# A change to a kernel

A Trainium2 kernel in raw Bass. Each change is traced through the code before it is run; then its result is given, and at the end why.

## The inputs

From the reference program:

~~~python
kernel_name = 'mk_decoder_postln_d1_seqx_r2_d645f7'
~~~

The reference program's inputs, by name, type and shape:

~~~text
x: float32 [32, 100, 512]
ctx_1024: float32 [32, 722, 512]
L0_attn_Wq: float32 [512, 512]
L0_attn_Wk: float32 [512, 512]
L0_attn_Wv: float32 [512, 512]
L0_attn_Wo: float32 [512, 512]
L0_attn_bo: float32 [512]
L0_attn_w: float32 [16]
L0_attn_v: float32 [16]
L0_xattn_Wq: float32 [512, 512]
L0_xattn_bq: float32 [512]
L0_xattn_Wk: float32 [512, 512]
L0_xattn_bk: float32 [512]
L0_xattn_Wv: float32 [512, 512]
L0_xattn_bv: float32 [512]
L0_xattn_Wo: float32 [512, 512]
L0_xattn_bo: float32 [512]
L0_ffn_w_gate: int32 [1536, 512]
L0_ffn_w_up: int32 [1536, 512]
L0_ffn_w_down: int32 [512, 1536]
~~~

## The kernel

This version passes the check below. Parts that the changes do not touch are left out, as marked.

~~~python
from contextlib import ExitStack
import math
import concourse.bass as bass
from concourse import mybir
B, T, S, D, H = 32, 100, 722, 512, 16
HD = D // H
F = 1536
P = 128
KD = D // P
KF = F // P
N = B * T
GT = 640
NG = N // GT
TT = GT // P
HALF = GT // 2
HALF_P = P // 2
QUADS = H // 4
# ... lines 18 to 31 left out
def wait(eng, sem, value):
    if isinstance(value, int) and value <= 0:
        return
    eng.wait_ge(sem, value)
# ... lines 36 to 40 left out
def col(base, width):
    return slice(base, base + width) if isinstance(base, int) else bass.ds(base, width)
def products(pe, out, terms, chunks, lhs, rhs):
    last = None
    for k in range(chunks):
        for n, (a, b) in enumerate(terms):
            last = pe.matmul(out, lhs(a, k), rhs(b, k),
                             start=(k == 0 and n == 0), stop=(k == chunks - 1 and n == len(terms) - 1))
    return last
SPLIT = ((0, 0), (0, 1), (1, 0))
class Split:
    def __init__(self, sb, name, shape):
        self.parts = [sb(name + "_high", shape, F32R), sb(name + "_low", shape, F32R)]
    def __getitem__(self, part):
        return self.parts[part]
def split_weights(raws, targets, staging, sem_loaded, sem_high, sem_low, present=0):
# ... lines 57 to 59 left out
    def load(sp, which=every):
        for n in which:
            wait(sp, sem_high, KD * (n - 1))
            wait(sp, sem_low, KD * (n - 1))
            sp.dma_start(staging[n % 2], raws[n]).then_inc(sem_loaded[n % 2], 16)
    def high(act, which=every, chunks=range(KD)):
        for n in which:
            for k in chunks:
                wait(act, sem_loaded[n % 2], loaded(n))
                act.activation(targets[n][0][:, k, :], staging[n % 2][:, k, :], ACT.Copy).then_inc(sem_high, 1)
    def low(dve, which=every, chunks=range(KD)):
        for n in which:
            for k in chunks:
                wait(dve, sem_high, KD * n + k + 1)
                wait(dve, sem_loaded[n % 2], loaded(n))
# ... lines 75 to 81 stand in the diff
    UNITS = 2 * HALVES + TT
    TOTAL = NG * UNITS
# ... lines 84 to 87 left out
    BLOCKS = P // 32
# ... lines 89 to 92 left out
    with ExitStack() as ctx, ExitStack() as of_attention, ExitStack() as of_units, ExitStack() as of_outputs:
        def sb(name, shape, dt=F32):
            return of_attention.enter_context(nc.sbuf_tensor("A_" + name, shape, dt))
        def right(held, name, shape, dt=F32):
            return held.enter_context(nc.sbuf_tensor(name, shape, dt, side="right"))
        def unit_sb(name, shape, dt=F32):
            return right(of_units, "A_" + name, shape, dt)
        def out_sb(name, shape, dt=F32):
            return right(of_outputs, "C_" + name, shape, dt)
        def psum(name):
            return ctx.enter_context(nc.psum_tensor("A_" + name, [P, 512], F32))
# ... lines 104 to 107 left out
        W = [Split(unit_sb, n, [P, KD, D]) for n in ("wq", "wk", "wv")]
# ... lines 109 to 111 left out
        qk_out = [[unit_sb(f"{n}_out{h}", [P, KD, HALF]) for h in range(2)] for n in "qk"]
# ... lines 113 to 119 left out
        vs = [sb(f"v{i}", [T, D]) for i in range(3)]
        e = [sb(f"e{i}", [P, H, P]) for i in range(2)]
        turned = sb("turned", [P, BLOCKS, H, 32])
        pT = [wv_raw[:, :, :].rearrange("p k n -> p (k n)").rearrange("p (a h r) -> p a h r", a=BLOCKS, r=32),
              sb("pT", [P, BLOCKS, H, 32])]
        neg_max = sb("neg_max", [T, 2, H])
        rowsum, inv = sb("rowsum", [T, 2, HH]), sb("inv", [T, 2, HH])
        oo = [sb(f"o{i}", [P, QUADS, T]) for i in range(2)]
        ps_s = ctx.enter_context(nc.psum_tensor("A_ps_s", [P, 4, 512], F32))
# ... lines 129 to 136 left out
        w_high, w_low, rows_loaded = sem("A_w_high"), sem("A_w_low"), sem("A_rows_loaded")
# ... lines 138 to 146 stand in the diff
        turn_done, pv_done, o_done = (sem("A_" + n) for n in ("turn_done", "pv_done", "o_done"))
        moved, diag_done, cleared = sem("A_moved"), sem("A_diag_done"), sem("A_cleared")
        o_stored = [sem("A_o_stored0"), sem("A_o_stored1")]
        a_freed, b_freed = sem("A_freed"), sem("B_freed")
        ARGS = 2 + H
        def block_of(r):
            h = 0 if r < HALVES else 1
            r -= 0 if h == 0 else HALVES + 2
            return r // KD, r % KD, h
        def units_before(s):
            return min(TOTAL, BEFORE + -(-TOTAL * s // B))
        def slot(s, i):
            first, last = units_before(s), units_before(s + 1)
            return range(min(first + i, last), min(first + i + 1, last) if i < 3 else last)
# ... lines 161 to 166 stand in the diff
            assert units_before(s) > last_unit(s)
            assert units_before(s + 1) > UNITS * g + V_UNIT[r // P]
        bo_b, bq_c = out_sb("bo_b", [P, D]), out_sb("bq_c", [P, KD])
        oraw, os = out_sb("oraw", [P, KD, GT]), Split(out_sb, "o", [P, KD, GT])
# ... lines 171 to 173 left out
        mv = [out_sb(f"mv{i}", [P, 2]) for i in range(2)]
# ... lines 175 to 185 stand in the diff
        ctx0 = Split(lambda n, shape, dt: nc.alloc_sbuf_tensor_at(n, shape, dt, offset=ctx_at + (n[-3:] == "low") * 4 * KD * S),
                     "D_ctx0", [P, KD, S])
        ctx0_raw = [staging[k // 2][:, :, :].rearrange("p k n -> p (k n)")[:, k % 2 * S:(k % 2 + 1) * S] for k in range(KD)]
# ... lines 189 to 205 left out
        assert KD <= NG - 1
        with nc.Block() as block:
            c_load, c_high, c_low = split_weights([r.rearrange("(k p) n -> p k n", p=P) for r in raws], norm_w + cross,
                                                  [t[:, :, :] for t in staging], w_loaded_c, w_high_c, w_low_c, present=2)
# ... lines 210 to 216 stand in the diff
                        sp.wait_ge(first_low, KD)
                    sp.dma_start(xraw[:, :, :], x_cols[:, :, col(g * GT, GT)]).then_inc(x_loaded, 16)
                def store_unit(u):
                    g, r = divmod(u, UNITS)
                    if r in V_UNIT:
# ... lines 222 to 239 stand in the diff
                    sp.wait_ge(v_stored[n % V_RING], 16 * (n // V_RING + 1))
                    sp.dma_start(vs[b % 3][:, :], v_d[col(b * T, T), :]).then_inc(v_loaded[b % 3], 16)
                def move(b):
                    sp.wait_ge(turn_done, 2 * (b + 1))
                    wait(sp, pv_done, b - 1)
                    if b == 0:
                        sp.wait_ge(cleared, 4)
                    for d in range(1, BLOCKS):
                        for a in range(d, BLOCKS):
                            j = a - d
                            sp.dma_start(pT[b % 2][32 * j:32 * (j + 1), a, :, :],
# ... lines 251 to 257 stand in the diff
                      .then_inc(o_loaded, 16)
                def load_x1(g):
                    wait(sp, r_done, TT * g)
                    sp.dma_start(xb[:, :, :], x[col(g * GT, GT), :].rearrange("(i p) n -> p i n", p=P))\
# ... lines 262 to 271 left out
                def load_ints(g):
                    for j, w in enumerate((w_gate, w_up, w_down)):
                        wait(sp, biggest_done, 3 * (g - 1) + j + 1)
                        if j < 2:
                            src, dst = w[col(g * P, P), :], ints[j][:, :]
                        else:
                            src = w[col(g * (KF // KD * P), KF // KD * P), :].rearrange("(a p) n -> p a n", p=P)
                            dst = ints[j][:, :].rearrange("p (a n) -> p a n", n=D)
# ... lines 280 to 301 left out
                def first_outputs(i):
                    sp.dma_start(oraw[:, :, i * P:(i + 1) * P],
                                 o_d.rearrange("(k p) t -> p k t", p=P)[:, :, i * P:(i + 1) * P]).then_inc(o_loaded, 16)
# ... lines 305 to 307 left out
                for s in range(B + 3):
# ... lines 309 to 311 left out
                    while asked < B and (asked <= s or asked == s + 1 and s > 0 and last_unit(asked) < units_before(s - 1)):
                        load_qk(asked)
                        asked += 1
# ... lines 315 to 318 left out
                    if s >= 4:
# ... lines 320 to 330 stand in the diff
                        first_outputs(0)
# ... lines 332 to 335 left out
                    if s == LAST_UNITS + 3:
                        sp.dma_start(bo_b[:, :], bo.rearrange("(a n) -> a n", a=1).broadcast_to([P, D]))\
                          .then_inc(b_loaded, 16)
                        sp.dma_start(bq_c[:, :], bq).then_inc(b_loaded, 16)
# ... lines 340 to 371 left out
            def _(pool):
# ... lines 373 to 377 left out
                def split_x(g, k):
                    if k == 0:
                        wait(pool, unit_done, UNITS * (g - 1))
                        pool.wait_ge(x_loaded, 16 * g)
                    pool.tensor_copy(xs[g % 2][0][:, k, :], xraw[:, k, :]).then_inc(x_high, 1)
                    pool.wait_ge(x_high, 2 + KD * (g - 1) + k)
                    pool.tensor_tensor(xs[g % 2][1][:, k, :], xraw[:, k, :], xs[g % 2][0][:, k, :].bitcast(F32),
                                       ALU.subtract).then_inc(x_low, 1)
# ... lines 386 to 390 left out
                def copy_diagonal(b, splits):
# ... lines 392 to 395 left out
                    for a in range(BLOCKS):
                        rows = slice(32 * a, 32 * (a + 1))
                        pool.tensor_copy(pT[b % 2][rows, a, :, :], turned[rows, a, :, :]).then_inc(diag_done, 1)
                    pool.wait_ge(diag_done, BLOCKS * (b + 1))
                def add_bias(g, i):
                    if i == 0:
# ... lines 402 to 407 stand in the diff
                pool.tensor_copy(xs[0][0][:, :, second], xraw[:, :, second]).then_inc(x_high, 1)
# ... lines 409 to 424 stand in the diff
                    if s >= 2:
# ... lines 426 to 429 left out
                    for g in range(2, NG):
# ... lines 431 to 451 left out
            def _(act):
                def high_w(n, k):
# ... lines 454 to 460 left out
                    act.activation(W[n][0][:, k, :], raw[:, k, :], ACT.Copy).then_inc(w_high, 1)
# ... lines 462 to 468 left out
                def take_unit(u):
                    g, r = divmod(u, UNITS)
                    act.wait_ge(unit_done, u + 1)
                    if r in V_UNIT:
                        n = TT * g + V_UNIT.index(r)
                        wait(act, v_stored[n % V_RING], 16 * (n // V_RING))
# ... lines 475 to 482 stand in the diff
                    wait(act, inv_done, 2 * (b - 1) + half + 1)
# ... lines 484 to 488 left out
                def take_result(b):
                    act.wait_ge(pv_done, b + 1)
                    wait(act, o_stored[b % 2], 16 * (b // 2))
                    act.activation(oo[b % 2][:, :, :], ps_o[:, :].rearrange("p (m t) -> p m t", m=QUADS)[:, :, 0:T],
                                   ACT.Copy).then_inc(o_done, 1)
                def high_o(g, i):
# ... lines 495 to 497 left out
                    act.activation(os[0][:, :, cols], oraw[:, :, cols], ACT.Copy).then_inc(o_high, 1)
# ... lines 499 to 727 left out
            def _(pe):
                def unit(u):
# ... lines 730 to 738 left out
                    if r in V_UNIT:
                        i = V_UNIT.index(r)
                        pe.wait_ge(w_low, 3 * KD)
                        products(pe, out[:, 0:D], SPLIT, KD,
                                 lambda a, k: x[a][:, k, i * P:(i + 1) * P],
                                 lambda a, k: W[2][a][:, k, :]).then_inc(unit_done, 1)
                        return
                    which, m, h = block_of(r)
                    pe.wait_ge(w_low, KD * which + m + 1 if which == 0 else 2 * KD)
                    products(pe, out[:, 0:HALF], SPLIT, KD,
# ... lines 749 to 755 stand in the diff
                            r = slice(HD * j, HD * (j + 1))
                            last = pe.matmul(ps_s[0:T, j, m * T:(m + 1) * T], qs[b % 2][r, m, :], ks[b % 2][r, m, :],
                                             start=True, stop=True, tile_position=(HD * j, 0))
                    last.then_inc(s_done, 1)
                def weighted_sum(b):
# ... lines 761 to 764 left out
                    for bank in range(QUADS):
                        for m in range(4):
                            c = (4 * m + bank) * HD
                            last = pe.matmul(ps_o[HD * m:HD * (m + 1), bank * P:(bank + 1) * P], vs[b % 3][:, c:c + HD],
                                             pT[b % 2][0:T, :, 4 * bank + m, :], start=True, stop=True, tile_position=(0, HD * m))
                    last.then_inc(pv_done, 1)
# ... lines 771 to 830 left out
def phase_cross_and_feed_forward(nc, sem, passed, ctxT, cq_d, held, bk, bv, o_d, x1_d, wo, bo, w_gate, w_up, w_down, biggest, out):
    ST = -(-S // P)
    LAST = S - (ST - 1) * P
    PARTS = 3
    PART = -(-S // PARTS)
    BANK_HALF = 256
    HALVES = ((0, 362), (362, S))
    PAIRS = H // 2
    KU = 2 * QUADS
# ... lines 840 to 845 stand in the diff
    QUERY_STEP = (2, 4, 6, 7)
# ... lines 847 to 855 left out
    with ExitStack() as ctx:
        W, ident, minus_half, biggest1, biggest_all, inexact, ctx0, q_stored = held
        every_weight = 2 * 2 * KD * D * 4
        one_ctx = 2 * KD * S * 4
        low = nc.sbuf_base - every_weight
        class Region:
            def __init__(self, start, end):
                self.at, self.end = start, end
            def __call__(self, name, shape, dt=F32):
                held = nc.alloc_sbuf_tensor_at(name, shape, dt, offset=self.at)
                self.at += -(-4 * math.prod(shape[1:]) // 32) * 32
                assert self.at <= self.end
                return held
        rest_size = 104512
        rest_at = (nc.sbuf_usable_end - rest_size) // 32 * 32
        inputs = Region(nc.sbuf_base, rest_at)
        even_at, odd_at = inputs.at, inputs.at + one_ctx
        inputs.at = odd_at
# ... lines 874 to 879 stand in the diff
        qs = rest("D_queries", [P, QUADS, BLOCKS, 32])
        vs = [rest("D_values0", [P, ST, D]), None]
        e = [rest(f"D_e{i}", [P, 2, ST * P]) for i in range(2)]
        turned = [rest(f"D_turned{i}", [P, BLOCKS, 4, RUN]) for i in range(2)]
        vs[1] = rest("D_values1", [P, ST, D])
        pT = [rest(f"D_pT{i}", [P, BLOCKS, 4, RUN]) for i in range(2)]
        oo = [rest(f"D_o{i}", [P, QUADS, T]) for i in range(2)]
# ... lines 887 to 906 left out
        first, odd = Region(low, even_at), Region(odd_at, raw_at)
# ... lines 908 to 920 left out
        with ExitStack() as of_attention:
            ps_s = of_attention.enter_context(nc.psum_tensor("D_ps_s", [P, 4 * PARTS * BANK_HALF], F32))
        of_head = ps_s[:, :].rearrange("p (h a c) -> p h a c", h=4, a=PARTS)
        def psum(name):
            return ctx.enter_context(nc.psum_tensor(name, [P, 512], F32))
# ... lines 926 to 929 left out
        ps_d, ps_y = psum("E_ps_d"), psum("E_ps_y")
# ... lines 931 to 936 stand in the diff
        left_bank = sem("D_left_bank")
# ... lines 938 to 944 left out
        def moved_count(quad):
# ... lines 946 to 957 stand in the diff
            for k in range(KD):
                if b > 0:
                    piece_at.setdefault(PAIRS * (b - 2) + PIECE_STEP[k], []).append((b, k))
        for s in unit_at:
            unit_at[s].sort()
        every_step = range(FIRST, STEPS + SUM_AFTER)
        turn, unit_count, before = {}, {}, []
        for s in every_step:
            for item in ([("o", sum_at[s], 0)] if sum_at.get(s, TAIL) < TAIL else []) + unit_at.get(s, []):
                turn[item] = len(before)
                before.append(item)
                if item[0] != "o":
                    unit_count[item] = len(unit_count) + 1
        def bank(*item):
            return ps_p[0] if item[0] == "o" and item[1] >= TAIL else ps_p[turn[item] % 2]
# ... lines 973 to 979 stand in the diff
                return
            kind, b, n = before[turn[item] - 2]
# ... lines 982 to 988 stand in the diff
        int_loaded = [sem(f"E_int_loaded{i}") for i in range(SLOTS)]
# ... lines 990 to 1024 left out
        def place(t, n):
            return t[n][:, :].rearrange("p (k n) -> p k n", n=FC if n < 2 * KD else D)
        with nc.Block() as block:
            @block.sync
            def _(sp):
                c_rows = ctxT.rearrange("b (k p) t -> b p k t", p=P)
                o_rows = o_d.rearrange("(m p) t -> p m t", p=P)
                q_rows = cq_d.rearrange("(m p) t -> p m t", p=P)
# ... lines 1033 to 1038 stand in the diff
                def store(b):
                    sp.wait_ge(o_done, QUADS * (b + 1))
                    sp.dma_start(o_rows[:, :, col(b * T, T)], oo[b % 2][:, :, :]).then_inc(stored[b % 2], 16)
# ... lines 1042 to 1050 left out
                def load_o(g):
                    if later(g):
                        sp.wait_ge(o_low, split_before(g))
                    sp.dma_start(oraw[:, :, :], eo_rows[:, :, col(g * GT, GT)]).then_inc(o_loaded, 16)
# ... lines 1055 to 1061 left out
                def store_out(g, i):
                    n = TT * g + i
                    sp.wait_ge(normed["b"], n + 1)
                    dst = out.rearrange("(t p) n -> t p n", p=P)
# ... lines 1066 to 1068 left out
                def load_first_outputs():
                    sp.wait_ge(u_done, max(unit_count[i] for i in unit_count if i[1] == B - 2))
                    sp.wait_ge(c_low, KD * B)
                    sp.dma_start(wo_raw[:, :, :], wo.rearrange("(k p) n -> p k n", p=P)).then_inc(wo_loaded, 16)
                    for par in range(2):
                        sp.wait_ge(stored[par], 16 * (GT * 2 // T // 2 + 1))
                    sp.dma_start(acts_raw[:, :, :], eo_rows[:, :, 0:GT]).then_inc(o_loaded, 16)
                def load_weights(n):
                    wait(sp, int_done, n - SLOTS + 1)
                    sp.dma_start(place(w_int, n), piece(n)).then_inc(int_loaded[n % SLOTS], 16)
# ... lines 1079 to 1082 left out
                sp.wait_ge(q_stored, 64 * NG)
# ... lines 1084 to 1089 stand in the diff
                        move(QUADS * b - 1)
# ... lines 1091 to 1094 left out
                    if b > 0:
# ... lines 1096 to 1101 stand in the diff
                        load_ctx(b + 2, 3)
                    move(QUADS * b + 2)
                last = QUADS * B - 1
                move(last - 4)
                sp.dma_start(bo_b[:, :], bo.rearrange("(a n) -> a n", a=1).broadcast_to([P, D])).then_inc(bo_loaded, 16)
                for i in range(TT):
                    sp.dma_start(first_x1[i][:, :], x1_d[col(i * P, P), :]).then_inc(x1_loaded[i % 2], 16)
# ... lines 1109 to 1111 left out
                sp.wait_ge(u_done, len(unit_count))
# ... lines 1113 to 1140 left out
            def _(pool):
# ... lines 1142 to 1151 left out
                def split_piece(b, k):
                    if k == 0:
                        wait(pool, u_done, max((unit_count[i] for i in unit_count if i[1] == b - 2), default=0))
                    wait_apart(pool, c_loaded[k % 2], 32 * (b - 1) + 16 * (k // 2) + 16, passed)
                    pool.tensor_copy(cs[b % 2][0][:, k, :], craw[k % 2][:, :]).then_inc(c_high, 1)
# ... lines 1157 to 1162 stand in the diff
                        pool.wait_ge(x1_loaded[i % 2], 16 * slot_count(g, i) + 16)
# ... lines 1164 to 1172 left out
                def low_h(g):
                    for u in range(HU):
# ... lines 1175 to 1182 left out
                        pool.tensor_tensor(hs[1][:, c, cols], gated[u % 2][:, :], hs[0][:, c, cols].bitcast(F32),
                                           ALU.subtract).then_inc(hl_done, 1)
                def low_of(target, source, sem_high, k, sem_low):
                    pool.wait_ge(sem_high, k + 1)
                    pool.tensor_tensor(target[1][:, k, :], source[:, k, :], target[0][:, k, :].bitcast(F32),
                                       ALU.subtract).then_inc(sem_low, 1)
                def body(g):
                    low_h(g)
                    for i in range(TT):
# ... lines 1192 to 1203 stand in the diff
                for s in range(-PAIRS, MAIN):
                    if s >= 0:
                        normalise_first(s)
                    if s in queries_at:
# ... lines 1208 to 1213 stand in the diff
                pool.wait_ge(bo_loaded, 16)
# ... lines 1215 to 1232 left out
            def _(act):
                def take_keys(b, u):
                    m, (first, end) = u // 2, HALVES[u % 2]
                    act.wait_ge(u_done, unit_count["k", b, u])
                    wait(act, s_done, QUADS * (b - 1) + m + 1)
                    act.activation(ks[:, m, first:end], bank("k", b, u)[:, 0:end - first], ACT.Identity,
                                   bias=bk_c[:, m:m + 1]).then_inc(k_done, 1)
                def take_values(b, i):
                    rows = P if i < ST - 1 else LAST
                    act.wait_ge(u_done, unit_count["v", b, i])
# ... lines 1243 to 1248 stand in the diff
                    act.activation(e[n // 2 % 2][:, n % 2, 0:PARTS * PART].rearrange("p (a c) -> p a c", a=PARTS),
                                   parts_of(n), ACT.Exp, bias=neg_max[:, n % 4:n % 4 + 1],
                                   accum_out=rowsum[:, n % 4:n % 4 + 1]).then_inc(exp_done, 1)
                def normalise_second(s):
                    act.wait_ge(inv_done, 2 * s + 2)
                    head = e[s % 2][:, 1, 0:S]
                    act.activation(head, head, ACT.Copy, scale=inv[:, 2 * (s % 2) + 1:2 * (s % 2) + 2])\
                       .then_inc(norm_done[1], 1)
                def move_diagonal(s):
# ... lines 1258 to 1260 left out
                    for a in ((0, 2), (1, 3))[s % 2]:
                        rows = slice(32 * a, 32 * (a + 1))
                        act.dma_start(pT[quad % 2][rows, a, :, :], turned[quad % 2][rows, a, :, :])\
# ... lines 1264 to 1270 stand in the diff
                        move_diagonal(s)
# ... lines 1272 to 1362 left out
            def _(dve):
# ... lines 1364 to 1380 left out
                def take_result(quad):
                    b, m = quad // QUADS, quad % QUADS
                    dve.wait_ge(pv_done, quad + 1)
                    if m == 0:
# ... lines 1385 to 1395 stand in the diff
                    maximum(2 * s)
                    maximum(2 * s + 1)
                def rest_of_step(s):
                    if s in sum_at:
                        take_result(sum_at[s])
# ... lines 1401 to 1405 left out
                def step(s):
# ... lines 1407 to 1506 left out
            def _(pe):
                def keys_unit(b, u):
                    m, (first, end) = u // 2, HALVES[u % 2]
                    if u == 0:
                        pe.wait_ge(c_low, KD * (b + 1))
                    wait_bank(pe, "k", b, u)
                    products(pe, bank("k", b, u)[:, 0:end - first], SPLIT, KD,
                             lambda a, k: W[0][a][:, k, m * P:(m + 1) * P],
                             lambda a, k: cs[b % 2][a][:, k, first:end]).then_inc(u_done, 1)
# ... lines 1516 to 1528 stand in the diff
                    def part(j, a):
                        first, end = a * PART, min(a * PART + PART, S)
                        rows = slice(HD * j, HD * (j + 1))
                        return pe.matmul(of_head[:, j, a, 0:end - first],
                                         qs[rows, m, :, :].rearrange("p a q -> p (a q)"), ks[rows, m, first:end],
# ... lines 1534 to 1544 left out
                def weighted_sum(quad):
# ... lines 1546 to 1558 stand in the diff
                last = QUADS * B - 1
                def project_o(g, i):
# ... lines 1561 to 1563 left out
                    elif i == 0:
# ... lines 1565 to 1571 stand in the diff
                             lambda a, k: wos[a][:, k, :]).then_inc(y_done, 1)
                def transpose_x2(g, i):
# ... lines 1574 to 1576 left out
                    for k in range(KD):
                        last = pe.transpose(ps_t[i % 2][:, k * P:(k + 1) * P], x2[:, i, k * P:(k + 1) * P],
                                            ident[:, :])
                    last.then_inc(t_done, 1)
                def feed_forward(w, view):
                    both = ((0, 0), (0, 1))
                    def gate_and_up(g):
                        for u in range(HU):
# ... lines 1585 to 1593 left out
                            for ps, which in ((ps_g, 0), (ps_u, 1)):
                                last = products(pe, ps[u % 2][:, 0:HALF], both, KD,
# ... lines 1596 to 1656 left out
def build_decoder(nc, x, xT, ctxT, a_wq, a_wk, a_wv, a_wo, a_bo, a_w, a_v,
                  x_wq, x_bq, x_wk, x_bk, x_wv, x_bv, x_wo, x_bo, w_gate, w_up, w_down, out):
    with ExitStack() as ctx:
        def sem(name):
            return ctx.enter_context(nc.semaphore(name))
# ... lines 1662 to 1675 stand in the diff
def kernel(x, ctx_1024, L0_attn_Wq, L0_attn_Wk, L0_attn_Wv, L0_attn_Wo, L0_attn_bo, L0_attn_w, L0_attn_v,
# ... lines 1677 to 1705 left out
~~~

## The check

Each version is built for the chip and then run in the instruction-level simulator with its race detector on. The run must end, and the outputs must be finite and agree with the reference within bounds. A version can fail by a data race, a semaphore race, a deadlock, NaN or inf, wrong values, a read of memory that it has not written, or a refusal by the build. The simulator fills memory that was never written with NaN and refuses most reads of bytes that still belong to an earlier tile. The race detector takes semaphore waits and drains, with what follows from them, as order. Queue order serves between TensorE's matmuls and transposes, except in the row-tile case below; on another engine it does not order a compute instruction's write after an earlier compute instruction's read, whatever the distance. It also counts as data races, when nothing orders them, two engines on one PSUM bank and 32-partition quadrant, reads included; two matmuls from different row tiles of one tiling mode into one bank and quadrant; and two Pool instructions in which different Q7 cores both read or both write the same 16 partitions, the cores being counted from each operand's start partition. A wait on an engine's compute instruction covers its earlier compute instructions. Most reads of SBUF or PSUM bytes last written under another tensor's name are refused, padding included.

## Change 1, to the kernel above

~~~diff
--- before.py
+++ after.py
@@ -75,7 +75,7 @@
                 dve.tensor_tensor(targets[n][1][:, k, :], staging[n % 2][:, k, :],
                                   targets[n][0][:, k, :].bitcast(F32), ALU.subtract).then_inc(sem_low, 1)
     return load, high, low
-def phase_self_attention(nc, sem, passed, xT, wq, wk, wv, w, v, q_d, k_d, v_d, o_d, x, bo, bq, x1_d, cq_d, raws, cross_w,
+def phase_self_attention(nc, sem, passed, xT, wq, wk, wv, w, v, v_d, o_d, x, bo, bq, x1_d, cq_d, raws, cross_w,
                          w_gate, w_up, w_down, biggest, ctxT):
     next_w = raws[0:2]
     HALVES = 2 * KD
@@ -138,9 +138,8 @@
         next_loaded, consts = sem("A_next_loaded"), sem("A_consts")
         arg_done, arg_exp, rhat_step, rhat_done = (sem("A_" + n) for n in ("arg_done", "arg_exp", "rhat_step", "rhat_done"))
         unit_done, unit_out = sem("A_unit_done"), sem("A_unit_out")
-        qk_stored = [[sem(f"A_{n}_stored{h}") for h in range(2)] for n in "qk"]
         v_stored = [sem(f"A_v_stored{i}") for i in range(V_RING)]
-        qk_loaded = [sem("A_qk_loaded0"), sem("A_qk_loaded1")]
+        qk_loaded = [sem(f"A_qk_loaded{i}") for i in range(4)]
         v_loaded = [sem(f"A_v_loaded{i}") for i in range(3)]
         s_done, rel_done, max_done = (sem("A_" + n) for n in ("s_done", "rel_done", "max_done"))
         exp_done, inv_done, norm_done = (sem("A_" + n) for n in ("exp_done", "inv_done", "norm_done"))
@@ -161,6 +160,12 @@
         def last_unit(b):
             g, r = divmod(b * T + T - 1, GT)
             return UNITS * g + (HALVES - 1 if r < HALF else 2 * HALVES + 1)
+        def pieces(b):
+            first, end = b * T // HALF, (b * T + T - 1) // HALF
+            cuts = [b * T] + [HALF * end] * (end - first) + [b * T + T]
+            return [(c // HALF % 2, c % HALF, c - b * T, d - c) for c, d in zip(cuts, cuts[1:])]
+        def qk_count(b):
+            return 16 * sum(2 * len(pieces(c)) for c in range(b % 4, b + 1, 4))
         assert units_before(LAST_UNITS) < units_before(LAST_UNITS + 1) == TOTAL
         for s in range(B):
             g, r = divmod(s * T + T - 1, GT)
@@ -175,11 +180,11 @@
         var_eps = [out_sb(f"var_eps{i}", [P, 1]) for i in range(2)]
         rstd = [out_sb(f"rstd{i}", [P, 1]) for i in range(2)]
         x1 = out_sb("x1", [P, TT, D])
+        norm_w = [Split(lambda n, shape, dt: right(of_outputs, n, shape, dt), n, [P, KD, D]) for n in ("self_wo", "cross_wq")]
         x1s = Split(out_sb, "x1s", [P, KD, GT])
         qo = out_sb("qo", [P, KD, GT])
         ints = [out_sb(f"ints{j}", [P, F], I32) for j in range(3)]
         piece_max = out_sb("piece_max", [P, 3])
-        norm_w = [Split(lambda n, shape, dt: right(of_outputs, n, shape, dt), n, [P, KD, D]) for n in ("self_wo", "cross_wq")]
         of_attention.close()
         cross = [Split(cross_w, n, [P, KD, D]) for n in ("cross_wk", "cross_wv")]
         ctx_at = nc.sbuf_base
@@ -210,7 +215,7 @@
             @block.sync
             def _(sp):
                 x_cols = xT.rearrange("(k p) t -> p k t", p=P)
-                tiled = [d.rearrange("(m p) t -> p m t", p=P) for d in (q_d, k_d, o_d)]
+                o_tiled = o_d.rearrange("(m p) t -> p m t", p=P)
                 def load_x(g):
                     sp.wait_ge(x_low, 1 + KD * (g - 1))
                     if g == 1:
@@ -222,18 +227,13 @@
                         n = TT * g + V_UNIT.index(r)
                         sp.wait_ge(unit_out, u + 1)
                         sp.dma_start(v_d[col(n * P, P), :], v_out[n % V_RING][:, :]).then_inc(v_stored[n % V_RING], 16)
-                        return
-                    which, m, h = block_of(r)
-                    if m == KD - 1:
-                        sp.wait_ge(unit_out, u + 1)
-                        sp.dma_start(tiled[which][:, :, col(g * GT + h * HALF, HALF)], qk_out[which][h][:, :, :])\
-                          .then_inc(qk_stored[which][h], 16)
                 def load_qk(b):
-                    g, r = divmod(b * T + T - 1, GT)
                     wait(sp, s_done, b - 1)
+                    sp.wait_ge(unit_out, last_unit(b) + 1)
                     for which, dst in ((0, qs), (1, ks)):
-                        sp.wait_ge(qk_stored[which][r // HALF], 16 * (g + 1))
-                        sp.dma_start(dst[b % 2][:, :, :], tiled[which][:, :, col(b * T, T)]).then_inc(qk_loaded[b % 2], 16)
+                        for h, c, first, size in pieces(b):
+                            sp.dma_start(dst[b % 2][:, :, first:first + size], qk_out[which][h][:, :, c:c + size])\
+                              .then_inc(qk_loaded[b % 4], 16)
                 def load_v(b):
                     n = (b * T + T - 1) // P
                     wait(sp, pv_done, b - 2)
@@ -251,7 +251,7 @@
                                          turned[32 * a:32 * (a + 1), j, :, :]).then_inc(moved, 16)
                 def store_o(b):
                     sp.wait_ge(o_done, b + 1)
-                    sp.dma_start(tiled[2][:, :, col(b * T, T)], oo[b % 2][:, :, :]).then_inc(o_stored[b % 2], 16)
+                    sp.dma_start(o_tiled[:, :, col(b * T, T)], oo[b % 2][:, :, :]).then_inc(o_stored[b % 2], 16)
                 def load_o(g):
                     wait(sp, o_low, TT * g)
                     sp.dma_start(oraw[:, :, :], o_d.rearrange("(k p) t -> p k t", p=P)[:, :, col(g * GT, GT)])\
@@ -320,11 +320,11 @@
                         store_o(s - 4)
                     if 2 <= s < B + 2:
                         move(s - 2)
+                    if asked == s + 1 < B and last_unit(asked) < units_before(s + 1):
+                        load_qk(asked)
+                        asked += 1
                     if s == LAST_UNITS + 1:
                         sp.wait_ge(unit_done, TOTAL)
-                        for which in range(2):
-                            for h in range(2):
-                                sp.wait_ge(qk_stored[which][h], 16 * NG)
                         for i in range(V_RING):
                             sp.wait_ge(v_stored[i], 16 * ((TT * NG - i + V_RING - 1) // V_RING))
                         sp.sem_inc(a_freed, 1)
@@ -402,6 +402,9 @@
                         pool.wait_ge(xb_loaded, 16 * (g + TT))
                     pool.tensor_tensor(xb[:, i, :], xb[:, i, :], bo_b[:, :], ALU.add).then_inc(xb_done, 1)
                 pool.memset(minus_half[:, :], -0.5).then_inc(consts, 1)
+                for tile in e:
+                    pool.memset(tile[:, :, :], 0.0).then_inc(cleared, 1)
+                pool.memset(pT[1][:, :, :, :], 0.0).then_inc(cleared, 1)
                 second = slice(HALF, GT)
                 pool.wait_ge(first_loaded[1], 16)
                 pool.wait_ge(w_low, KD)
@@ -409,16 +412,13 @@
                 pool.wait_ge(x_high, 1)
                 pool.tensor_tensor(xs[0][1][:, :, second], xraw[:, :, second], xs[0][0][:, :, second].bitcast(F32),
                                    ALU.subtract).then_inc(x_low, 1)
-                for k in range(KD):
+                for k in range(KD - 1):
                     split_x(1, k)
-                for tile in e:
-                    pool.memset(tile[:, :, :], 0.0).then_inc(cleared, 1)
-                pool.memset(pT[1][:, :, :, :], 0.0).then_inc(cleared, 1)
-                pool.wait_ge(w_low, 3 * KD)
-                pool.memset(pT[0], 0.0).then_inc(cleared, 1)
                 pool.wait_ge(rhat_step, 2 * QUADS + 1)
                 pool.affine_select(out=rhat[:, :, :], in_=rhat[:, :, :], compare_op=ALU.is_ge, fill=-MASK,
                                    base=0, pattern=[[0, H], [-1, T]], channel_multiplier=1).then_inc(rhat_done, 1)
+                split_x(1, KD - 1)
+                pool.memset(pT[0], 0.0).then_inc(cleared, 1)
                 pool.wait_ge(cleared, 4)
                 splits = 1 + KD
                 for s in range(1, B + 2):
@@ -475,8 +475,9 @@
                         act.activation(v_out[n % V_RING][:, :], ps_u[u % 3][:, 0:D], ACT.Copy).then_inc(unit_out, 1)
                         return
                     which, m, h = block_of(r)
-                    if m == 0:
-                        wait(act, qk_stored[which][h], 16 * g)
+                    if m == 0 and g > 0:
+                        b = (HALF * (2 * g - 1 + h) - 1) // T
+                        act.wait_ge(qk_loaded[b % 4], qk_count(b))
                     act.activation(qk_out[which][h][:, m, :], ps_u[u % 3][:, 0:HALF], ACT.Copy).then_inc(unit_out, 1)
                 def exps(b, half):
                     act.wait_ge(max_done, 2 * b + half + 1)
@@ -749,7 +750,7 @@
                              lambda a, k: W[which][a][:, k, m * P:(m + 1) * P],
                              lambda a, k: x[a][:, k, h * HALF:(h + 1) * HALF]).then_inc(unit_done, 1)
                 def scores(b):
-                    pe.wait_ge(qk_loaded[b % 2], 32 * (b // 2 + 1))
+                    pe.wait_ge(qk_loaded[b % 4], qk_count(b))
                     wait(pe, rel_done, b)
                     for m in range(QUADS):
                         for j in range(4):
@@ -840,6 +841,11 @@
     BLOCKS = P // 32
     QB = T // BLOCKS
     RUN = ST * 32
+    FOURS = (B - 2) // 4
+    FOURTH_V_STEP = (5, 7, 8, 9, 11)
+    TAIL_STEP = (-2, 1, 2, 3, 6, 6, 9, 9)
+    FULL = S - LAST
+    THIRD = 32
     STEPS = PAIRS * B
     SUM_AFTER = 6
     V_STEP = (5, 6, 7, 9, 10, 11)
@@ -874,6 +880,9 @@
         cs = [ctx0, Split(inputs, "D_ctx1", [P, KD, S])]
         raw_at = inputs.at
         craw = [inputs(f"D_craw{i}", [P, S]) for i in range(2)]
+        tails_raw = inputs("D_tails_raw", [P, KD, 3 * P])
+        tails = Split(inputs, "D_tails", [P, KD, 3 * P])
+        fourth = [inputs(f"D_values_fourth{i}", [P, D]) for i in range(2)]
         rest = Region(rest_at, nc.sbuf_usable_end)
         ks = rest("D_keys", [P, QUADS, S])
         qraw = rest("D_qraw", [P, QUADS, T])
@@ -931,6 +940,8 @@
         b_loaded, consts = sem("D_b_loaded"), sem("D_consts")
         c_loaded = [sem("D_c_loaded0"), sem("D_c_loaded1")]
         c_high, c_low = sem("D_c_high"), sem("D_c_low")
+        t_loaded, t_high, t_low = sem("D_t_loaded"), sem("D_t_high"), sem("D_t_low")
+        t_clear = sem("D_t_clear")
         q_loaded, q_done = sem("D_q_loaded"), sem("D_q_done")
         u_done, k_done, v_done = sem("D_u_done"), sem("D_k_done"), sem("D_v_done")
         s_done, max_done, exp_done = sem("D_s_done"), sem("D_max_done"), sem("D_exp_done")
@@ -946,12 +957,25 @@
             return 16 * BLOCKS * BLOCKS * (quad // QUADS + 1)
         def moved_sem(quad):
             return moved[quad % QUADS]
-        unit_at, sum_at, piece_at, queries_at = {}, {}, {}, {}
+        def of_four(b):
+            return (b - 2) // 4, (b - 2) % 4 if 2 <= b < 4 * FOURS + 2 else None
+        def is_fourth(b):
+            return of_four(b)[1] == 3
+        def shares(b):
+            return of_four(b)[1] in (0, 1, 2)
+        def values_taken(b, n=None):
+            taken = sum(ST + shares(a) - is_fourth(a) for a in range(b))
+            return taken + (0 if n is None else n + 1 + (shares(b) and n == ST - 1))
+        unit_at, sum_at, piece_at, queries_at, tail_at = {}, {}, {}, {}, {}
+        for q in range(FOURS):
+            for i in range(2 * KD):
+                tail_at.setdefault(PAIRS * (4 * q + 1) + TAIL_STEP[i], []).append((q, i // 2, i % 2))
         for b in range(B):
             for u in range(KU):
                 unit_at.setdefault(PAIRS * (b - 1) + u + 2, []).append(("k", b, u))
-            for i in range(ST):
-                unit_at.setdefault(PAIRS * (b - 1) + V_STEP[i], []).append(("v", b, i))
+            for i in range(ST - is_fourth(b)):
+                step = FOURTH_V_STEP[i] if is_fourth(b) else V_STEP[i]
+                unit_at.setdefault(PAIRS * (b - 1) + step, []).append(("v", b, i))
             for m in range(QUADS):
                 sum_at[PAIRS * b + 2 * m + SUM_AFTER] = QUADS * b + m
                 queries_at[PAIRS * (b - 1) + QUERY_STEP[m]] = (b, m)
@@ -973,7 +997,7 @@
         def wait_bank(pe, *item):
             if item[0] == "o" and item[1] >= TAIL:
                 pe.wait_ge(k_done, KU * B)
-                pe.wait_ge(v_done, ST * B)
+                pe.wait_ge(v_done, values_taken(B))
                 pe.wait_ge(o_done, item[1])
                 return
             if turn[item] < 2:
@@ -982,7 +1006,7 @@
             if kind == "k":
                 pe.wait_ge(k_done, KU * b + n + 1)
             elif kind == "v":
-                pe.wait_ge(v_done, ST * b + n + 1)
+                pe.wait_ge(v_done, values_taken(b, n))
             else:
                 pe.wait_ge(o_done, b + 1)
         wo_loaded, wo_high, wo_low = sem("E_wo_loaded"), sem("E_wo_high"), sem("E_wo_low")
@@ -1033,6 +1057,15 @@
                 def load_ctx(b, k):
                     wait(sp, c_low, KD * b + k - 1)
                     sp.dma_start(craw[k % 2][:, :], c_rows[b, :, k, :]).then_inc(c_loaded[k % 2], 16)
+                def load_tails(q):
+                    wait(sp, t_low, KD * q)
+                    for i in range(3):
+                        sp.dma_start(tails_raw[:, :, i * P:i * P + LAST], c_rows[4 * q + 2 + i, :, :, FULL:S])\
+                          .then_inc(t_loaded, 16)
+                    for i in range(3):
+                        first, end = FULL + THIRD * i, min(FULL + THIRD * (i + 1), S)
+                        sp.dma_start(tails_raw[:, :, (i + 1) * P - THIRD:(i + 1) * P - THIRD + end - first],
+                                     c_rows[4 * q + 5, :, :, first:end]).then_inc(t_loaded, 16)
                 def load_q(b):
                     wait(sp, q_done, QUADS * b)
                     sp.dma_start(qraw[:, :, :], q_rows[:, :, col(b * T, T)]).then_inc(q_loaded, 16)
@@ -1084,6 +1117,8 @@
                 load_q(0)
                 load_ctx(1, 2)
                 load_ctx(1, 3)
+                sp.wait_ge(t_clear, 1)
+                load_tails(0)
                 for b in range(B - 1):
                     load_q(b + 1)
                     if b > 0:
@@ -1096,6 +1131,8 @@
                         store(b - 1)
                     if b + 2 == B:
                         load_first_outputs()
+                    if b % 4 == 3 and (b + 1) // 4 < FOURS:
+                        load_tails((b + 1) // 4)
                     move(QUADS * b + 1)
                     if b + 2 < B:
                         load_ctx(b + 2, 2)
@@ -1157,6 +1194,16 @@
                     pool.wait_ge(c_high, KD * b + k + 1)
                     pool.tensor_tensor(cs[b % 2][1][:, k, :], craw[k % 2][:, :],
                                        cs[b % 2][0][:, k, :].bitcast(F32), ALU.subtract).then_inc(c_low, 1)
+                def split_tails(q, k, low):
+                    if k == 0 and not low:
+                        wait(pool, u_done, unit_count["v", 4 * q, ST - 1] if q else 0)
+                        pool.wait_ge(t_loaded, 96 * (q + 1))
+                    if not low:
+                        pool.tensor_copy(tails[0][:, k, :], tails_raw[:, k, :]).then_inc(t_high, 1)
+                    else:
+                        pool.wait_ge(t_high, KD * q + k + 1)
+                        pool.tensor_tensor(tails[1][:, k, :], tails_raw[:, k, :], tails[0][:, k, :].bitcast(F32),
+                                           ALU.subtract).then_inc(t_low, 1)
                 last = QUADS * B - 1
                 def add_bias(g, i):
                     if later(g):
@@ -1192,12 +1239,14 @@
                         add_bias(g + 1, i)
                         rstd_of("b", TT * g + i)
                         rstd_of("a", TT * (g + 1) + i)
+                pool.memset(tails_raw[:, :, :], 0.0).then_inc(t_clear, 1)
                 pool.wait_ge(q_stored, 64 * NG)
                 for i in range(2):
+                    pool.memset(fourth[i][:, :], 0.0).then_inc(consts, 1)
                     pool.memset(e[i][:, :, S:ST * P], 0.0).then_inc(consts, 1)
                     pool.memset(vs[i][:, ST - 1, :], 0.0).then_inc(consts, 1)
                 pool.memset(qs[:, :, :, :], 0.0).then_inc(consts, 1)
-                pool.wait_ge(consts, 6)
+                pool.wait_ge(consts, 8)
                 pool.wait_ge(all_max, 1)
                 pool.partition_all_reduce(biggest_all[:, :], biggest1[:, :], P, bass.bass_isa.ReduceOp.max)\
                     .then_inc(all_max, 1)
@@ -1208,6 +1257,8 @@
                         block_queries(*queries_at[s])
                     for b, k in piece_at.get(s, []):
                         split_piece(b, k)
+                    for q, k, low in tail_at.get(s, []):
+                        split_tails(q, k, low)
                     if s >= MAIN - 2:
                         for k in range(2):
                             low_of(acts, acts_raw, o_high, 2 * (s - MAIN + 2) + k, o_low)
@@ -1243,6 +1294,12 @@
                     if i == 0:
                         wait(act, pv_done, QUADS * (b - 1))
                     act.activation(vs[b % 2][0:rows, i, :], bank("v", b, i)[0:rows, 0:D], ACT.Copy).then_inc(v_done, 1)
+                    if shares(b) and i == ST - 1:
+                        q, j = of_four(b)
+                        first = THIRD * j
+                        size = min(THIRD, LAST - first)
+                        act.activation(fourth[q % 2][first:first + size, :],
+                                       bank("v", b, i)[P - THIRD:P - THIRD + size, 0:D], ACT.Copy).then_inc(v_done, 1)
                 def exps(n):
                     act.wait_ge(max_done, 2 * (n // 2) + 2)
                     wait(act, turn_done, 2 * (n // 2) - 2)
@@ -1264,7 +1321,7 @@
                            .then_inc(moved_sem(quad), 16)
                 act.sem_inc(c_high, KD)
                 act.wait_ge(q_stored, 64 * NG)
-                act.wait_ge(consts, 6)
+                act.wait_ge(consts, 8)
                 act.wait_ge(b_loaded, 32)
                 def step(s):
                     if s >= STEPS:
@@ -1385,11 +1442,11 @@
                         wait(dve, stored[b % 2], 16 * (b // 2))
                     dve.tensor_scalar(oo[b % 2][:, m, :], bank("o", quad, 0)[:, 0:T], bv_c[:, m:m + 1], None, ALU.add)\
                        .then_inc(o_done, 1)
+                dve.sem_inc(c_low, KD)
                 dve.tensor_reduce(biggest1[:, :], biggest[:, :], AX.X, ALU.max).then_inc(all_max, 1)
                 dve.memset(of_head[:, :, PARTS - 1, PART - 1:PART], FAR).then_inc(consts, 1)
-                dve.sem_inc(c_low, KD)
                 dve.wait_ge(b_loaded, 32)
-                dve.wait_ge(consts, 6)
+                dve.wait_ge(consts, 8)
                 dve.wait_ge(all_max, 2)
                 dve.tensor_scalar(inexact[:, :], biggest_all[:, :], EXACT, None, ALU.is_gt).then_inc(flagged, 1)
                 def maxima(s):
@@ -1516,13 +1573,20 @@
                 def values_unit(b, i):
                     rows = P if i < ST - 1 else LAST
                     wait_bank(pe, "v", b, i)
+                    if shares(b) and i == ST - 1:
+                        pe.wait_ge(t_low, KD * (of_four(b)[0] + 1))
+                        place = slice(of_four(b)[1] * P, of_four(b)[1] * P + P)
+                        products(pe, bank("v", b, i)[:, 0:D], SPLIT, KD,
+                                 lambda a, k: tails[a][:, k, place],
+                                 lambda a, k: W[1][a][:, k, :]).then_inc(u_done, 1)
+                        return
                     products(pe, bank("v", b, i)[0:rows, 0:D], SPLIT, KD,
                              lambda a, k: cs[b % 2][a][:, k, i * P:i * P + rows],
                              lambda a, k: W[1][a][:, k, :]).then_inc(u_done, 1)
                 def scores(quad):
                     b, m = quad // QUADS, quad % QUADS
                     if quad == 0:
-                        pe.wait_ge(consts, 6)
+                        pe.wait_ge(consts, 8)
                     pe.wait_ge(q_done, quad + 1)
                     pe.wait_ge(k_done, KU * b + 2 * m + 2)
                     wait(pe, exp_done, 4 * quad)
@@ -1546,13 +1610,14 @@
                     b, m = quad // QUADS, quad % QUADS
                     pe.wait_ge(moved_sem(quad), moved_count(quad))
                     if m == 0:
-                        pe.wait_ge(v_done, ST * (b + 1))
+                        pe.wait_ge(v_done, values_taken(b + 1))
                     wait_bank(pe, "o", quad, 0)
                     out = bank("o", quad, 0)
                     for i in range(ST):
+                        values = fourth[of_four(b)[0] % 2] if is_fourth(b) and i == ST - 1 else vs[b % 2][:, i, :]
                         for j in range(4):
                             c = m * P + j * HD
-                            last = pe.matmul(out[HD * j:HD * (j + 1), 0:T], vs[b % 2][:, i, c:c + HD],
+                            last = pe.matmul(out[HD * j:HD * (j + 1), 0:T], values[:, c:c + HD],
                                              pT[quad % 2][:, :, j, 32 * i:32 * i + QB],
                                              start=(i == 0), stop=(i == ST - 1), tile_position=(0, HD * j))
                     last.then_inc(pv_done, 1)
@@ -1565,7 +1630,7 @@
                         pe.wait_ge(o_low, KD)
                         pe.wait_ge(wo_low, KD)
                         pe.wait_ge(k_done, KU * B)
-                        pe.wait_ge(v_done, ST * B)
+                        pe.wait_ge(v_done, values_taken(B))
                         pe.wait_ge(o_done, TAIL)
                     wait(pe, sum_done["a"], n)
                     products(pe, ps_y[:, :], SPLIT, KD, lambda a, k: acts[a][:, k, i * P:(i + 1) * P],
@@ -1662,14 +1727,14 @@
         def dram(name, shape):
             return nc.dram_tensor(name, shape, F32, kind="Internal").ap()
         passed = sem("passed")
-        q_d, k_d, v_d = dram("self_q", [D, N]), dram("self_k", [D, N]), dram("self_v", [N, D])
+        v_d = dram("self_v", [N, D])
         o_d, x1_d = dram("self_o", [D, N]), dram("x1", [N, D])
         cq_d, co_d = dram("cross_q", [D, N]), dram("cross_o", [D, N])
         biggest = ctx.enter_context(nc.sbuf_tensor("biggest", [P, 3], F32))
         with ExitStack() as outer:
             def cross_w(name, shape, dt):
                 return outer.enter_context(nc.sbuf_tensor(name, shape, dt))
-            held = phase_self_attention(nc, sem, passed, xT, a_wq, a_wk, a_wv, a_w, a_v, q_d, k_d, v_d, o_d, x, a_bo,
+            held = phase_self_attention(nc, sem, passed, xT, a_wq, a_wk, a_wv, a_w, a_v, v_d, o_d, x, a_bo,
                                         x_bq, x1_d, cq_d, (a_wo, x_wq, x_wk, x_wv), cross_w, w_gate, w_up, w_down, biggest, ctxT)
             phase_cross_and_feed_forward(nc, sem, passed, ctxT, cq_d, held, x_bk, x_bv, co_d, x1_d, x_wo, x_bo,
                                          w_gate, w_up, w_down, biggest, out)
~~~

### Trace

**Step 1. Hunks in order.**
- The `q_d`, `k_d` parameters, DRAM tensors and `qk_stored` go. `qk_loaded` grows from 2 to 4 semaphores.
- `pieces` and `qk_count` are new. `load_qk` now copies `qk_out` to `qs`/`ks` inside SBUF.
- `norm_w` moves ahead of `x1s`, `qo`, `ints`.
- SP gains a second `load_qk` place in each slot. The `a_freed` release loses four waits.
- Pool setup is reordered, and `wait_ge(w_low, 3 * KD)` before `memset(pT[0])` goes.
- `take_unit` waits on `qk_loaded`.
- In the cross phase, `tails_raw`, `tails`, `fourth` and `t_loaded/t_high/t_low/t_clear` are added. `v_done` counts become `values_taken`, `consts` goes from 6 to 8, and `dve.sem_inc(c_low)` moves up.

**Step 2. `pieces`.** T=100, HALF=320.
- b=0: 0..100 gives (0,0,0,100).
- b=3: cuts 300, 320, 400 give (0,300,0,20) and (1,0,20,80).
- b=16: 1600 is 5·320, first=end=5, one piece (1,0,0,100).
- b=31: 3100..3200 is half 9, giving (1,220,0,100), which ends at 320.

Parity of the half equals h. Each piece gives two DMAs, and `qk_count` counts 16 for each. All readers wait for full counts, so partial engine completions cannot satisfy them.

**Step 3. Is `qk_out` written before every reader is finished?** `BEFORE` is left out. The asserts force at least 10 (s=12: BEFORE+40 > 49). With 10, unit 21 (g=1, h=0) falls in slot 3, unit 31 in slot 6, 42 in 9, 52 in 12, 63 in 16, 73 in 19, 84 in 22, 94 in 25. The awaited b is 3, 6, 9, 12, 15, 19, 22, 25. Load b was issued after `s_done >= b-1`, so loads up to b-2 are complete. Load b-1 uses another semaphore. However `act.wait_ge(unit_done, u + 1)` covers earlier PE work, and with `BEFORE` at 10 PE's `scores(b-1)`, which waited for load b-1, belongs to an earlier slot. The PE slot body is left out; on that reading this closes.

**Step 4. Can that wait hang?** Load 3 needs `unit_out >= 18` and scores(1); the overwriting unit is 21. Load 12 needs 50 against unit 52; load 25 needs 92 against 94. At the end of slot s the new SP place issues load s+1 if it was not issued already, and the existing assert makes its unit condition true. It stands after `move(s-2)`, so with `BEFORE` at 10 ACT in slot s waits for a load already queued in s-1. No cycle appears.

**Step 5. Semaphore reuse.** Load b+4 is issued only after scores(b+2), so all of load b's increments have landed by then. A wait for `qk_count(b)` can be met by load b's own increments only.

**Step 6. `a_freed` while `qk_out` is still read.** LAST_UNITS is 28 for BEFORE=10. The release is in slot 29, while load 31 is issued in slot 30. Load 30 in slot 29 waits `s_done >= 29`, so load 28, the last reader of half 8, is finished. Still live are `qk_out[*][1]`, read by 29..31.

Sizes on the right side, writing D0 for the end of `x1`: the old `ints` would lie at D0+30720..49152. Now `norm_w` takes D0..D0+32768, `x1s` to +53248, `qo` to +63488, `ints` to +81920. Printed tensors up to `x1` make 43232 bytes plus lines 171-173 (left out). With an `xb` of 10240 there, D0 is about 53 to 58 thousand. `W` is 49152 and `xs` 40960, so `q_out1` starts no earlier than about 95232, past `norm_w`. `qo`, written only in the output stage after scores, covers one live half. The exact edge with `ints` hangs on hidden lines. The moved declaration answers this danger, not certainly in every byte.

The dropped `qk_stored` waits also guarded ACT's writes. Load 30 waits `unit_out >= 102`, and units 102 to 104 are V units held by `v_stored`. That closes it.

**Step 7. Pool setup.** `e` and `pT[1]` are their own tensors, so an earlier memset clobbers nothing. `pT[0]` is a view of `wv_raw`. Its memset formerly waited for `w_low >= 12`. Now `rhat_step >= 9`, `w_low >= 4` and the x waits precede it. Does `rhat_step` come after the value weight's low split? The DVE and ACT orders are left out. If DVE makes the last `rhat_step` after its splits, a wait on it covers them. This remains the weakest point of the first phase. Moving `split_x(1, 3)` behind `affine_select` makes no cycle in the printed lines, since group 1 is first used around slot 3.

**Step 8. Space of the cross phase.** `inputs`: 23104·2 + 2912·2 + 6144 + 12288 + 4096 = 74560. With about 208 KiB (about 212,800 bytes) usable, `rest_at` is about 108,300, so `sbuf_base` may be about 33,750. Weights 32768 plus `biggest`, `ident` and four small tensors at 32 each make 33440. It fits by about 300 bytes, if nothing else is held.

**Step 9. `memset(tails_raw)` before `wait_ge(q_stored, ...)`.** It lies at about 85472..91616, depth 121376..127520 from the top. New `qo` ends at D0+63488, at most about 121 thousand, so the bytes are those of `ints`. Those were consumed by the maximum in groups before the last (`assert KD <= NG - 1`). `tails` and `fourth` are written after `q_stored`. With the estimated D0 no race follows.

**Step 10. Tails.** LAST=82, FULL=640. Own tails fill columns 0..81 of each 128; thirds fill 96..127, and the last 96..113. The gaps keep the memset's zeros. SP waits `t_clear` first. Six DMAs give 96, and the wait is `96*(q+1)`. Pool splits at steps 32q+6..32q+17, PE uses them from 32q+19 after `t_low >= 4(q+1)`. Overwriting `tails` for q+1 waits for `unit_count["v", 4(q+1), 5]`, the last sharer; PE's `t_low` wait also orders Pool's older reads. SP reloads in b=4q-1 after `t_low >= 4q`, reached at step 32q-15. No cycle.

**Step 11. Values.** M=128 yields rows 0..81 and 96..127. ACT copies partitions 96.. to 32j, quadrant starts on both sides; sizes are 32, 32, 18. Rows 82..127 of `fourth` stay zero. `values_taken`: a sharer counts 7, a fourth 5, others 6; total 192+21−7=206. Bank release after a sharer's last unit waits for both copies. Writing `fourth[q%2]` again is two fours later, after ACT's `pv_done` wait at i=0. `weighted_sum` waits `values_taken(b+1)`, which includes the earlier thirds.

**Step 12. Setup counts.** `consts`: 2·3 + 1 + 1 = 8, and all four printed waiters changed. The `c_low` increment now precedes DVE's `consts` memset, so Pool's later increments are ordered behind it.

**Step 13. Weighing.** No printed line fails. The riskiest new access is the direct read of `qk_out`, held by `act.wait_ge(qk_loaded[b % 4], qk_count(b))`. Residual risks are the hidden order before `memset(pT[0])` and byte edges at `ints`; either would show as a race. The forecast is a pass.

Verdict before the run: it passes the check (chance of passing: 77 in 100).

### Result

The version read memory that it had not written, or went out of bounds.

~~~text
RuntimeError: Attempt to read data for sbuf tensor C_qo (id: 78) accessed memory that's potentially conflicting with
  - D_tails_raw_7934 (line 871, 
~~~

## Trying a fix

The message says that a read of `C_qo` (id 78) met bytes claimed by `D_tails_raw_7934`; line 871 belongs to that second tensor, and the text is cut there. `qo` is read by the stores that `q_stored` presumably counts. The change put `pool.memset(tails_raw[:, :, :], 0.0)` in front of `pool.wait_ge(q_stored, 64 * NG)`, so `tails_raw` was written while a read of `qo` was still to come. Step 9 placed these bytes over `ints`, from an estimate of D0 with `qo` ending near 121 thousand against 121376; the run refutes that estimate. A repair must order the memset after the stores. Moving it behind the wait needs no new address or count. The printed memsets of `fourth`, `e`, `vs` and `qs` already stand there, and `load_tails` follows SP's own `q_stored` wait.

~~~diff
--- before.py
+++ after.py
@@ -1240,6 +1240,6 @@
                         rstd_of("b", TT * g + i)
                         rstd_of("a", TT * (g + 1) + i)
+                pool.wait_ge(q_stored, 64 * NG)
                 pool.memset(tails_raw[:, :, :], 0.0).then_inc(t_clear, 1)
-                pool.wait_ge(q_stored, 64 * NG)
                 for i in range(2):
                     pool.memset(fourth[i][:, :], 0.0).then_inc(consts, 1)
~~~

Pool now writes `tails_raw` only after the full `q_stored` count, so no counted store can still read `qo` there. No count or size changes. SP waits for `t_clear` after its own `q_stored` wait, and Pool needs nothing from `load_tails` before its memset, so no cycle arises. What remains is a fault hidden by the first one: likely candidates are the unshown order before `memset(pT[0])`, or late reads of `ints` under the new bytes. A pass is favoured. Chance of passing: 80 in 100.

The patched version passed the check.

The run confirms that the memset behind `pool.wait_ge(q_stored, 64 * NG)` cures the fault; the patched version was not run on a chip. That `q_stored` counts the stores of `qo` rests on left-out lines, and the try says "presumably". The patch gives up only the zeroing of `tails_raw` ahead of that wait. The try's "must" is too strong: a layout in which `tails_raw` shares no byte with `qo` would also remove the conflict; none was run. The run shows no fault at `memset(pT[0])` or `ints`.

## Why change 1 failed

Bytes placed by address may be overwritten only after the last reads and writes of the earlier buffer there. Before the change, Pool's printed setup memsets of the cross phase stood behind `q_stored`. The Trainium skill's page "Trainium Architecture — The Big Picture" calls unsynchronised access to one memory by parallel engines a real hazard. If the refused read is the query store, a chip could store zeros as cross-attention queries; this was not run.

The trace in hindsight. Step 9 went wrong. It quoted the memset before `wait_ge(q_stored, ...)`, then closed it with an estimated layout: "at most about 121 thousand" for the end of `qo`. Lines 171-173 and the exact `sbuf_base` are left out, so that was no proof. Its own figures already failed: D0 up to 58 thousand plus 63488 gives about 121488, beyond the 121376 where it put the near edge of `tails_raw`. A base lower than the assumed 33440 would move that edge farther out, but the figure was not fixed.

Step 9's "so the bytes are those of `ints`" and "no race follows" and step 13's "No printed line fails" rest on that layout and fall with it. The overlap showed as a refused read, not as the race that step 13 expected. The printed code offered a better test: Pool's other setup memsets of `rest` and `inputs` buffers stand behind `q_stored`, and only the new one stood before it.

Step 6 examined the `norm_w` move only for `qk_out`. The same move pushes `qo` 32768 bytes deeper from the right end, toward the next phase's region. The order before `memset(pT[0])`, left open in step 7, and the `ints` edge of step 6 are unchanged in the patched version, which passed.

To carry over. When a new buffer placed by address is written before the wait that retires the previous phase's buffers, demand exact byte ranges or something else that orders the write. An estimate whose margin is a few hundred bytes closes nothing, especially when the same change also moves the old buffers.
